# A change to a kernel

A Trainium2 kernel in raw Bass. Each change is traced through the code before it is run; then its result is given, and at the end why.

## The inputs

From the reference program:

~~~python
kernel_name = 'mk_flamingo_gated_d2_seqx_r8_421dc9'
~~~

The reference program's inputs, by name, type and shape:

~~~text
x: float32 [4, 256, 256]
ctx_1024: float32 [4, 256, 128]
mask_BxS2_bf1: bool [4, 256]
g_xattn: float32 [2]
g_ffn: float32 [2]
L0_xattn_in_proj_w: float32 [256, 128]
L0_xattn_conv_w: float32 [256, 1, 4]
L0_xattn_conv_b: float32 [256]
L0_xattn_x_proj_w: float32 [40, 256]
L0_xattn_dt_proj_w: float32 [256, 8]
L0_xattn_dt_proj_b: float32 [256]
L0_xattn_A_log: float32 [256, 16]
L0_xattn_D: float32 [256]
L0_ffn_gate_w: float32 [64, 256]
L0_ffn_wg: float32 [64, 256, 96]
L0_ffn_wu: float32 [64, 256, 96]
L0_ffn_wd: float32 [64, 96, 256]
L1_xattn_Wq: float32 [256, 2048]
L1_xattn_Wk: float32 [128, 1024]
L1_xattn_Wv: float32 [128, 1024]
L1_xattn_Wo: float32 [2048, 256]
L1_ffn_w1: float32 [1024, 256]
L1_ffn_b1: float32 [1024]
L1_ffn_ln_g: float32 [1024]
L1_ffn_ln_b: float32 [1024]
L1_ffn_w2: float32 [256, 1024]
L1_ffn_b2: float32 [256]
~~~

## The kernel

This version passes the check below. Parts that the changes do not touch are left out, as marked.

~~~python
from contextlib import ExitStack
import concourse.bass as bass
from concourse import mybir
ALU = mybir.AluOpType
ACT = mybir.ActivationFunctionType
AX = mybir.AxisListType
F32 = mybir.dt.float32
F32R = mybir.dt.float32r
BF16 = mybir.dt.bfloat16
I32 = mybir.dt.int32
U32 = mybir.dt.uint32
U8 = mybir.dt.uint8
P = 128
class Chain:
    def __init__(self, engine, sem):
        self.engine, self.sem, self.base, self.n = engine, sem, 0, 0
    def step(self, ins):
        self.n += 1
        ins.then_inc(self.sem, 1)
    def wait(self, back=0):
        self.engine.wait_ge(self.sem, self.base + self.n - back)
    def link(self, ins):
        self.step(ins)
        self.wait()
B, L, H, DM = 4, 256, 256, 128
NT = B * L // P
NS, NCONV, DTR = 16, 4, 8
DT = H // P
E, K, CAP, I = 64, 8, 64, 96
# ... lines 30 to 34 left out
MAGIC = 12582912.0
GROUP = 4
RING = 4
NG = E // GROUP
ROW = H + E
PAD = NCONV - 1
MASKED = -1e30
def build_program(nc, t, out):
    with ExitStack() as ctx:
        mamba_scope = ExitStack()
        def sb(name, shape, dt=F32, scope=ctx):
            return scope.enter_context(nc.sbuf_tensor(name, shape, dt))
        def sem(name):
            return ctx.enter_context(nc.semaphore(name))
        ps = ctx.enter_context(nc.psum_tensor("ps", [P, 8, 512], F32))
# ... lines 50 to 53 left out
        ones = sb("ones", [P, P])
        onesb = sb("onesb", [P, P], BF16)
        before = sb("before", [P, P], BF16)
        mhalf = sb("mhalf", [P, 8])
# ... lines 58 to 61 left out
        gates = sb("gates", [P, 4])
        wtop = sb("wtop", [P, 4])
        tg = sb("tg", [P, 4])
        stats = sb("stats", [P, NT, 6])
        mv = sb("mv", [P, NT, 2])
        ve = sb("ve", [P, NT])
        rstd = sb("rstd", [P, NT])
        idx_x = sb("idx_x", [P, NG * 2], I32)
        idx_g = sb("idx_g", [P, NT * K], I32)
        mbias = sb("mbias", [P, B, L], BF16)
        alive = sb("alive", [P, B])
        wgu = sb("wgu", [P, RING, 2, GROUP, 2 * I])
        wdn = sb("wdn", [P, RING, GROUP, H])
        gwT = sb("gwT", [P, 2, E])
        pexp = sb("pexp", [P, NT, E])
        top8 = sb("top8", [P, NT, K])
        ebuf = sb("ebuf", [P, 8 * H])
        hT = sb("hT", [I, 2, 2 * P])
# ... lines 80 to 83 left out
        tokens = ebuf[0:E, 5 * H + 2 * CAP:5 * H + 3 * CAP]
        def msb(name, shape, dt=F32):
            return sb(name, shape, dt, mamba_scope)
        nmax = msb("nmax", [P, 4])
        lsub = msb("lsub", [P, 4, E])
        left = msb("left", [P, 4, E])
# ... lines 90 to 96 stand in the diff
        u = msb("u", [P, DT, B * L])
        dtv = msb("dtv", [P, DT, B * L])
        du = msb("du", [P, DT, B * L])
        sz = msb("sz", [P, NT, L])
        nmr = msb("nmr", [P, NT])
        split = msb("split", [P, B * L], BF16)
        picks = msb("picks", [P, 32], BF16)
        sel = msb("sel", [P, 2 * NS, P], BF16)
        dbu = msb("dbu", [P, 4, 512])
        brow = msb("brow", [P, 2, 512])
        hc = msb("hc", [P, 2, 512])
        hst = msb("hst", [P, 4, 512])
        mk8 = msb("mk8", [P, B, L], U8)
        gw_nat = msb("gw_nat", [E, H])
        win = msb("win", [P, DT, DM])
        xpw = msb("xpw", [DTR + 2 * NS, H])
        xpT = msb("xpT", [P, DT, P])
        dtwT = msb("dtwT", [P, H])
        wink = msb("wink", [P, DT, NCONV, DM])
        zeros = msb("zeros", [1, ROW])
        winT = msb("winT", [P, DT, NCONV, P])
        rest = msb("rest", [P, B * L])
        dtlow = msb("dtlow", [P, B * L])
        sp = [msb(f"sp{k}", [P, B * L]) for k in range(4)]
# ... lines 121 to 185 left out
        spare_act = sb("spare_act", [P, 2])
# ... lines 187 to 223 left out
        d_ctx, d_mask, d_win, d_small, d_x = sem("d_ctx"), sem("d_mask"), sem("d_win"), sem("d_small"), sem("d_x")
        d_zero, d_kv, d_qo, d_ffn = sem("d_zero"), sem("d_kv"), sem("d_qo"), sem("d_ffn")
        d_w = [sem(f"d_w{k}") for k in range(RING)]
        down_landed = ((d_ctx, 16), (d_mask, 16), (d_x, 16), (d_win, 32))
        more_landed = (d_zero, 32)
        d_rows = sem("d_rows")
        consts_ready, zeros_ready = sem("consts_ready"), sem("zeros_ready")
        wink_ready = sem("wink_ready")
        ctxT_in_psum, winT_in_psum, smallT_in_psum = sem("ctxT_in_psum"), sem("winT_in_psum"), sem("smallT_in_psum")
        ctxT_ready, winT_ready, smallT_ready = sem("ctxT_ready"), sem("winT_ready"), sem("smallT_ready")
        conv_done, u_ready = sem("conv_done"), sem("u_ready")
# ... lines 235 to 241 stand in the diff
        ve_ready, rstd_ready = sem("ve_ready"), sem("rstd_ready")
        nmr_ready, tg_ready = sem("nmr_ready"), sem("tg_ready")
        b_spread, c_spread, b_copied = sem("b_spread"), sem("c_spread"), sem("b_copied")
        da_ready, pool_dbu = sem("da_ready"), sem("pool_dbu")
# ... lines 246 to 260 left out
        wternT_in_psum, wternT_ready, mask_ready = sem("wternT_in_psum"), sem("wternT_ready"), sem("mask_ready")
# ... lines 262 to 291 left out
        def bank(k):
            return ps[:, k, :]
        def cols(ap, a, b):
            return ap[:, a:b]
        @block.sync
        def _(sp_):
            dma = sp_.dma_start
            dma(ctx_tm[:], t["ctx_1024"].rearrange("b (c p) d -> p (b c) d", p=P)).then_inc(d_ctx, 16)
# ... lines 300 to 314 stand in the diff
            sp_.wait_ge(zeros_ready, 1)
            dma(xrows[B * L:B * L + 1], zeros[:]).then_inc(d_zero, 16)
            dma(eout[SLOTS:SLOTS + 1], zeros[:, 0:H]).then_inc(d_zero, 16)
            def gate_up_load(g):
                slot = gate_up_slot(g)
                if g == RING:
                    sp_.wait_ge(wqT_in_psum, NKV)
                elif RING < g < NG - 1:
                    sp_.wait_ge(gu_done, g - RING + (g > 2 * RING))
                for k, name in enumerate(("L0_ffn_wg", "L0_ffn_wu")):
                    dma(gate_up_weights(slot)[:, k],
                        t[name][g * GROUP:g * GROUP + GROUP].rearrange("e (p j) i -> p e (j i)", j=2))\
                        .then_inc(d_w[slot] if slot < RING else (d_ffn, more_landed[0])[slot - RING], 16)
            def down_load(g):
                slot = g % RING if g < NG - 1 else RING
                if RING <= g < NG - 1:
                    sp_.wait_ge(down_done, g - RING + 1)
                dma(down_weights(slot)[0:I], t["L0_ffn_wd"][g * GROUP:g * GROUP + GROUP].rearrange("e i h -> i e h"))\
                    .then_inc(d_w[slot] if g < RING else down_landed[slot][0] if slot < RING else d_ffn, 16)
            for g in range(RING):
                gate_up_load(g)
# ... lines 336 to 342 stand in the diff
            dma(wq[:], t["L1_xattn_Wq"].rearrange("(j p) n -> p j n", p=P)).then_inc(d_qo, 16)
            dma(wo[:], t["L1_xattn_Wo"].rearrange("(h p) n -> p h n", p=P)).then_inc(d_qo, 16)
            gate_up_load(NG - 1)
            down_load(NG - 1)
            for hb in range(2):
                sp_.wait_ge(xn_ready, 4 * hb + 4)
                dma(xrows[512 * hb:512 * hb + 512, 0:H].rearrange("(c p) h -> p c h", p=P),
                    xn[:, 4 * hb:4 * hb + 4, :]).then_inc(d_rows, 16)
                sp_.wait_ge(chosen_ready, 2 * hb + 2)
                dma(xrows[512 * hb:512 * hb + 512, H:].rearrange("(c p) e -> p c e", p=P),
                    share[:, 4 * hb:4 * hb + 4, :]).then_inc(d_rows, 16)
            sp_.wait_ge(mn_done, NKV)
            sp_.wait_ge(d_ffn, 48)
            dma(w1, t["L1_ffn_w1"].rearrange("(c p) h -> p c h", p=P)).then_inc(d_ffn, 16)
            dma(w2, t["L1_ffn_w2"].rearrange("(c p) n -> p c n", p=P)).then_inc(d_ffn, 16)
            def put(g):
                sp_.wait_ge(eo_ready, g + 1)
                dma(eout[2 * P * g:2 * P * g + 2 * P].rearrange("(q p) h -> p q h", p=P), eo[:, g % 2])\
# ... lines 361 to 371 left out
            sp_.wait_ge(down_done, NG)
            sp_.wait_ge(combined, 2)
            for dst, name in ((b1v, "L1_ffn_b1"), (lng, "L1_ffn_ln_g"), (lnb, "L1_ffn_ln_b"), (b2v, "L1_ffn_b2")):
                dma(dst, t[name].partition_broadcast(P)).then_inc(d_kv, 16)
            out_rows = out.rearrange("b (c p) h -> b p c h", p=P)
            for b in range(B):
                if b + 1 < B:
                    sp_.wait_ge(f_out, b + 1)
                    dma(out_rows[b], yb).then_inc(d_out, 16)
            for k in range(2):
                sp_.wait_ge(f_out, B + k)
                dma(out_rows[B - 1][:, k], yb[:, k]).then_inc(d_out, 16)
            sp_.wait_ge(d_out, 16 * B + 16)
            for k in range(2):
                sp_.wait_ge(d_eo[k], 16 * (NG // 2))
            sp_.wait_ge(d_zero, 32)
        @block.gpsimd
        def _(pool):
            chain = Chain(pool, pool_steps)
            nc.gpsimd.memset(ident[:], 0.0).then_inc(pool_steps, 1)
            nc.gpsimd.memset(ones[:], 1.0).then_inc(pool_steps, 1)
# ... lines 393 to 395 left out
            chain.wait()
            chain.link(nc.gpsimd.affine_select(out=ident[:], in_=ident[:], compare_op=ALU.not_equal, fill=1.0, base=0,
                                               pattern=[[-1, P]], channel_multiplier=1))
            nc.gpsimd.tensor_copy(identb[:], ident[:]).then_inc(consts_ready, 1)
            nc.gpsimd.affine_select(out=before[:], in_=onesb[:], compare_op=ALU.is_gt, fill=0.0, base=0,
                                    pattern=[[1, P]], channel_multiplier=-1).then_inc(consts_ready, 1)
            nc.gpsimd.memset(mhalf[:], -0.5).then_inc(consts_ready, 1)
            for part in (0, 64, 96):
                chain.link(nc.gpsimd.affine_select(out=picks[:], in_=picks[:], compare_op=ALU.not_equal, fill=1.0,
                                                   base=-part, pattern=[[-1, 32]], channel_multiplier=1))
            nc.gpsimd.tensor_copy(sel[:], picks[:].unsqueeze(2).to_broadcast([P, 32, P])).then_inc(sel_ready, 1)
            nc.gpsimd.iota(claim, [[-1, B * L // 2]], base=B * L, channel_multiplier=0,
                           allow_small_or_imprecise_dtypes=True).then_inc(consts_ready, 1)
# ... lines 409 to 414 stand in the diff
                wait_count(pool, scanned, i - 3)
                nc.gpsimd.tensor_tensor(dbu[:, j, :], du[:, j % 2, 512 * hb:512 * hb + 512], brow[:, j // 2, :],
                                        ALU.mult).then_inc(pool_dbu, 1)
            def root(hb):
                pool.wait_ge(ve_ready, 2 + hb)
                nc.gpsimd.tensor_tensor(rstd[:, 4 * hb:4 * hb + 4], ve[:, 4 * hb:4 * hb + 4], mhalf[:, 0:4],
                                        ALU.pow).then_inc(rstd_ready, 1)
            def scale_out():
                pool.wait_ge(y_read, 1)
                for d in range(DT):
# ... lines 425 to 427 left out
            def normal_rows(c):
                pool.wait_ge(rstd_ready, 2)
                nc.gpsimd.tensor_scalar(xn[:, c, :], x[:, c, :], mv[:, c, 0:1], rstd[:, c:c + 1],
                                        ALU.subtract, ALU.mult).then_inc(xn_ready, 1)
            for j in range(4):
                if j < 2:
                    pool.wait_ge(du_ready, j + 1)
                drive(0, 0, j)
            with pool.Fori(1, NS // 2) as m:
                for j in range(4):
                    drive(0, m, j)
            for n in range(NS):
# ... lines 440 to 453 left out
            nc.gpsimd.iota(iota_e, [[1, E]], base=0, channel_multiplier=0, allow_small_or_imprecise_dtypes=True)\
                .then_inc(consts_ready, 1)
            nc.gpsimd.iota(iota_slot, [[CAP, E]], base=0, channel_multiplier=0, allow_small_or_imprecise_dtypes=True)\
                .then_inc(consts_ready, 1)
            nc.gpsimd.iota(iota_tok, [[1, L]], base=0, channel_multiplier=0, allow_small_or_imprecise_dtypes=True)\
                .then_inc(consts_ready, 1)
# ... lines 460 to 553 left out
            tail_root(1, 0, 1)
            tail_root(1, 1, 0)
            tail_root(1, 1, 1)
        @block.scalar
# ... lines 558 to 563 stand in the diff
                A(ctxT[:, 2 * k:2 * k + 2, PAD:], bank(k).rearrange("p (b l) -> p b l", b=2), ACT.Copy)\
                    .then_inc(ctxT_ready, 1)
            act.wait_ge(winT_in_psum, 1)
            A(winT[:, 1, 0, :], bank(4)[:, 0:P], ACT.Copy).then_inc(winT_ready, 1)
# ... lines 568 to 576 stand in the diff
                  bias=convb[:, 1:2]).then_inc(u_ready, 1)
                act.wait_ge(conv_done, hb + 1)
# ... lines 579 to 601 stand in the diff
                wait_count(act, scanned, i - 1)
                if isinstance(i, int) and i < 2:
                    act.wait_ge(dt_ready, i + 1)
                A(bank(d).rearrange("p (b l) -> p b l", b=2)[:, :, 1:],
                  dtv[:, d, 512 * hb:512 * hb + 512].rearrange("p (b l) -> p b l", b=2)[:, :, 1:],
                  ACT.Exp, scale=amat[:, d, bass.ds(2 * m + j // 2, 1)]).then_inc(da_ready, 1)
            def copy_b(hb, m, k):
                act.wait_ge(b_spread, 16 * hb + 2 * m + k + 1)
                wait_count(act, pool_dbu, 32 * hb + 2 * (2 * m + k) - 2)
                A(brow[:, k, :], bank(4), ACT.Copy).then_inc(b_copied, 1)
            def decays(hb, m):
                for j in range(4):
                    decay(hb, m, j)
                    if j % 2:
                        copy_b(hb, m + 1, j // 2)
            def rows_turned(hb, k):
                act.wait_ge(xnT_in_psum, 2 * hb + k + 1)
                A(dtv[:, k, 512 * hb:512 * hb + 512], bank(6 + k if hb else 5), ACT.Copy).then_inc(xnT_ready, 1)
            def exps_of(hb):
                act.wait_ge(lsub_ready, hb + 1)
                A(pexp[:, 4 * hb:4 * hb + 4, :], lsub[:], ACT.Exp).then_inc(pexp_ready, 1)
            def take_folded(n):
                g, k = n % NKV, 1 - n // NKV
                act.wait_ge(mn_done, n + 1)
                A((mqk, nvo)[k][0][:, 2 * g:2 * g + 2].rearrange("p a b c -> p (a b c)" if k == 0 else "p a b -> p (a b)"),
                  bank((n + 2) % 4), ACT.Copy)
# ... lines 628 to 635 stand in the diff
                hb, m, k = n // NS, n % NS // 2, n % 2
                for j in (2 * k, 2 * k + 1):
                    decay(hb, m, j)
                if n + 2 < 2 * NS:
                    copy_b((n + 2) // NS, (n + 2) % NS // 2, k)
                if n == NS + 10:
                    rows_turned(0, 0)
                if n == NS + 12:
                    rows_turned(0, 1)
                if n == NS + 15:
                    exps_of(0)
            for n, k in enumerate((2, 3, 0, 1)):
                act.wait_ge(kvT_in_psum, n + 1)
                dst = (wkT, wvT)[k // 2]
                A(dst[:, 4 * (k % 2):4 * (k % 2) + 4, :].rearrange("p a b -> p (a b)"), bank(k), ACT.Copy)\
# ... lines 651 to 661 left out
            A(pos, bank(4).rearrange("p (c e) -> p c e", c=NT), ACT.Copy).then_inc(pos_ready, 1)
            def turned_wq(g):
# ... lines 664 to 666 left out
                A(wqT[:, g % 2].rearrange("p a b -> p (a b)"), bank(6 + g % 2), ACT.Copy).then_inc(wqT_ready, 1)
# ... lines 668 to 672 left out
            def turn(g):
                act.wait_ge(xeT_in_psum, g + 1)
                wait_count(act, gu_done, g - 1)
                A(xeT[:, g % 2].rearrange("p q k c -> p (q k c)"), bank(g % 2), ACT.Copy).then_inc(xeT_ready, 1)
# ... lines 677 to 681 left out
            def turned_rows(g):
                act.wait_ge(turned_h, g + 1)
                wait_count(act, down_done, g - 1)
                A(hT[:, g % 2, :], ps[0:I, 6, 0:2 * P], ACT.Copy).then_inc(hT_ready, 1)
# ... lines 686 to 694 left out
            for k in range(4):
                act.wait_ge(wternT_in_psum, k + 1)
                dst = w1T[:, k, :] if k < 2 else w2T[:, 4 * k - 8:4 * k - 4, :].rearrange("p a b -> p (a b)")
                A(dst, bank((k + 1) % 4).bitcast(BF16), ACT.Copy).then_inc(wternT_ready, 1)
            def context_high(b):
                wait_count(act, s_done, NH * (b - 1))
                A(cT[0][:, b % 2], ctxT[:, b, PAD:], ACT.Copy).then_inc(c_hi, 1)
            def context_rows(b):
                wait_count(act, av_done, NH * (b - 1))
                A(cS[:, b % 2], ctx_tm[:, 2 * b:2 * b + 2, :], ACT.Copy, scale=alive[:, b:b + 1]).then_inc(rows_ready, 1)
            def norm_high(b):
                act.wait_ge(xnT3_in_psum, b + 1)
                A(xnT3[0][:, b % 2].rearrange("p a b -> p (a b)"), bank(2), ACT.Copy).then_inc(xnT3_hi, 1)
            def q_high(b, h):
# ... lines 709 to 711 left out
                A(qT[0][:, h % 2], bank(0)[:, 0:L], ACT.Copy).then_inc(q_hi, 1)
            def exps(b, h):
# ... lines 714 to 716 left out
                for tt in range(2):
                    last = A(pr[:, h % 2, tt, :], sneg[:, h % 2, tt, :], ACT.Exp, scale=-1.0,
                             bias=smin[:, h % 2, tt:tt + 1], accum_out=psum_[:, h % 2, tt:tt + 1])
                last.then_inc(p_exp, 1)
            def turned_p(b, h):
# ... lines 722 to 724 left out
                A(pT[:, h % 2].rearrange("p a b -> p (a b)"), bank(4), ACT.Copy).then_inc(pT_ready, 1)
            def o_high(b, h):
# ... lines 727 to 729 left out
                A(oT[0][:, h % 2], bank(3 + 2 * (h % 2))[:, 0:L], ACT.Copy).then_inc(o_hi, 1)
            def preload(at, function):
                A(spare_act[:, at:at + 1], mhalf[:, 0:1], function)
            def turned(f):
                act.wait_ge(f_qT_in_psum, f + 1)
                A(xqT, bank(2).bitcast(BF16)[:, 0:2 * H], ACT.Copy).then_inc(f_qT, 1)
            def silu(f, k):
                act.wait_ge(f_h, 2 * f + k + 1)
                A(hbuf[:, k, :], hbuf[:, k, :], ACT.Silu).then_inc(f_silu, 1)
# ... lines 739 to 750 left out
            def turned_hidden(f, k):
                act.wait_ge(f_hqT_in_psum, 2 * f + k + 1)
                A(hqT[:, FI * k:FI * k + FI], bank(7 - 5 * k).bitcast(BF16), ACT.Copy).then_inc(f_hqT, 1)
            def tail_turned(k):
                act.wait_ge(f_qT_in_psum, B + k)
                A(xqT[:, H * k:H * k + H], bank(k).bitcast(BF16)[:, 0:H], ACT.Copy).then_inc(f_qT, 1)
            def tail_silu(k, n):
                act.wait_ge(f_h, 2 * B - 2 + 2 * k + n + 1)
                part = hbuf[:, k, 512 * n:512 * n + 512]
                A(part, part, ACT.Silu).then_inc(f_silu, 1)
# ... lines 761 to 767 left out
            def tail_deviation():
                act.wait_ge(f_mean, B)
                A(squared, hbuf[:, 1, :], ACT.Square, bias=fmean[:, 1:2], accum_out=fdev[:, 1:2]).then_inc(f_act, 1)
# ... lines 771 to 774 left out
            def tail_rounded(k, n):
                act.wait_ge(f_scaled, 2 * B - 2 + 2 * k + n + 1)
                A(hq[:, FI * k + 512 * n:FI * k + 512 * n + 512], hbuf[:, k, 512 * n:512 * n + 512], ACT.Copy,
                  bias=-MAGIC).then_inc(f_hq, 1)
            def tail_turned_hidden(k, n):
                act.wait_ge(f_hqT_in_psum, 2 * B - 2 + 2 * k + n + 1)
                A(hqT[:, FI * k + 512 * n:FI * k + 512 * n + 512],
                  bank((7 - 5 * n, 3 + n)[k]).bitcast(BF16)[:, 0:512], ACT.Copy).then_inc(f_hqT, 1)
# ... lines 783 to 866 left out
        def _(pe):
            pe.wait_ge(consts_ready, 1)
# ... lines 869 to 879 left out
            for hb in range(2):
                pe.wait_ge(ctxT_ready, hb + 1)
                pe.wait_ge(winT_ready, 1)
                pe.matmul(bank(2 + hb), winT[:, 1, 0, :], ctxT[:, 2 * hb:2 * hb + 2, PAD:], start=True, stop=True)\
                    .then_inc(in_done, 1)
            def conv(hb):
                pe.wait_ge(winT_ready, 2)
                for k in range(NCONV):
# ... lines 888 to 894 stand in the diff
                pe.transpose(ps[:, 4, n_x * d:n_x * d + n_x], xpw[:, P * d:P * d + P], ident[0:n_x, 0:n_x])
            for d in range(DT):
                pe.transpose(ps[0:DTR, 5, P * d:P * d + P], dtw[:, d, :], ident[:])
# ... lines 898 to 903 stand in the diff
                for d in (1, 0):
                    pe.wait_ge(u_ready, 2 * hb + 2 - d)
# ... lines 906 to 920 stand in the diff
            def spread_b(hb, m, k):
                wait_count(pe, b_copied, 16 * hb + 2 * m + k)
                spread(hb, 2 * m + k, 4, b_spread)
            def spread_c(hb, m, k):
                spread(hb, NS + 2 * m + k, 6 + k, c_spread)
            def add_pair(hb, m, k):
                if hb and isinstance(m, int) and m + k == 0:
                    pe.wait_ge(y_read, 1)
                for j in (2 * k, 2 * k + 1):
                    i = 32 * hb + 4 * m + j
                    pe.wait_ge(hc_ready, i + 1)
                    pe.matmul(bank(2 + j % 2), ident[:], hc[:, j % 2, :], start=(isinstance(m, int) and m + k == 0),
                              stop=(isinstance(m, int) and m + k == NS // 2)).then_inc(y_added, 1)
            def turn_out(hb, b):
# ... lines 935 to 939 left out
                else:
                    pe.wait_ge(b_copied, 2 * NS)
                for lt in range(2):
                    for d in range(DT):
# ... lines 944 to 964 left out
            def turn_chosen(hb):
                pe.wait_ge(consts_ready, 2)
# ... lines 967 to 1130 left out
            for g in range(NG + 3):
# ... lines 1132 to 1135 left out
                if g == 0:
                    pe.wait_ge(wabs_ready, 1)
                    pe.matmul(ps[:, 7, 0:2], ones[:], wabs[:], start=True, stop=True).then_inc(summed, 1)
# ... lines 1139 to 1193 left out
            def values(b, h):
# ... lines 1195 to 1285 left out
            for slot in range(NH * B + 9):
# ... lines 1287 to 1294 left out
                if 4 <= slot < NH * B + 4:
                    values((slot - 4) // NH, (slot - 4) % NH)
# ... lines 1297 to 1325 left out
            tail_out(1)
        @block.vector
        def _(dve):
            V = nc.vector
# ... lines 1330 to 1337 stand in the diff
            last.then_inc(wink_ready, 1)
            def taps(hb, between):
                dve.wait_ge(in_done, hb + 1)
                found = bank(2 + hb).rearrange("p (b l) -> p b l", b=2)
                total = du[:, 1, 512 * hb:512 * hb + 512].rearrange("p (b l) -> p b l", b=2)
                chain.link(V.tensor_scalar(total, found, convw[:, 1, PAD:PAD + 1], None, ALU.mult))
                between()
                for k in range(PAD - 1, 0, -1):
                    back = PAD - k
                    chain.link(V.scalar_tensor_tensor(total[:, :, back:], found[:, :, 0:L - back], convw[:, 1, k:k + 1],
                                                      total[:, :, back:], ALU.mult, ALU.add))
                V.scalar_tensor_tensor(total[:, :, PAD:], found[:, :, 0:L - PAD], convw[:, 1, 0:1],
                                       total[:, :, PAD:], ALU.mult, ALU.add).then_inc(taps_done, 1)
            def nothing():
                return
# ... lines 1353 to 1359 stand in the diff
            chain.wait()
            for c in range(NT):
# ... lines 1362 to 1398 stand in the diff
            chain.wait()
# ... lines 1400 to 1407 stand in the diff
                dve.wait_ge(u_ready, 4)
                dve.wait_ge(dt_ready, d + 1)
                V.tensor_tensor(du[:, d], dtv[:, d], u[:, d], ALU.mult).then_inc(du_ready, 1)
            def scan(hb, m, j):
# ... lines 1412 to 1430 left out
            def sum_up(hb):
                dve.wait_ge(y_added, 32 * (hb + 1))
                for d in range(DT):
                    part = u[:, d, 512 * hb:512 * hb + 512]
                    last = V.scalar_tensor_tensor(part, part, dskip[:, d:d + 1], bank(2 + d), ALU.mult, ALU.add)
                last.then_inc(y_read, 1)
            def add_scan(hb, b):
                dve.wait_ge(yT_ready, 2 * hb + b + 1)
                dve.wait_ge(tg_ready, 1)
                part = x[:, 4 * hb + 2 * b:4 * hb + 2 * b + 2, :].rearrange("p c h -> p (c h)")
                V.scalar_tensor_tensor(part, bank(4 + b if hb else 5), tg[:, 0:1], part, ALU.mult, ALU.add)\
                    .then_inc(x1_ready, 1)
            def spread_stats(hb):
# ... lines 1444 to 1446 left out
                chain.wait()
                for c in range(4 * hb, 4 * hb + 4):
                    chain.step(V.bn_aggr(mv[:, c, :], stats[:, c, :]))
                chain.wait()
# ... lines 1451 to 1458 left out
            def choose(hb):
# ... lines 1460 to 1462 left out
                chain.wait()
                for c in range(4):
                    chain.step(V.match_replace(left[:, c, :], top8[:, 4 * hb + c, :], pexp[:, 4 * hb + c, :], -1.0))
                chain.wait()
# ... lines 1467 to 1474 left out
            def claim_tokens(hb):
                dve.wait_ge(chosenT_in_psum, hb + 1)
                dve.wait_ge(consts_ready, 4)
# ... lines 1478 to 1519 left out
            for c in range(4, NT):
                V.tensor_scalar(xn[:, c, :], x[:, c, :], mv[:, c, 0:1], rstd[:, c:c + 1],
                                ALU.subtract, ALU.mult).then_inc(xn_ready, 1)
# ... lines 1523 to 1538 left out
            V.tensor_scalar(idx_x[:], ps[:, 0, 0:E // 2], -1.0, float(B * L), ALU.mult, ALU.add).then_inc(idx_x_ready, 1)
            V.tensor_scalar(slot_tok, ps[:, 0, 0:E // 2], -1.0, float(B * L), ALU.mult, ALU.add).then_inc(idx_x_ready, 1)
# ... lines 1541 to 1545 left out
            def choice_slots():
                dve.wait_ge(pos_ready, 2)
                dve.wait_ge(consts_ready, 6)
# ... lines 1549 to 1551 left out
            def slots_of(c):
                chain.wait()
# ... lines 1554 to 1558 left out
            def choice_indices():
                chain.wait()
# ... lines 1561 to 1573 left out
            def ternary(k, step):
                flat = (w1.rearrange("p a h -> p (a h)"), w2.rearrange("p a b -> p (a b)"))[k]
                chain.wait()
# ... lines 1577 to 1582 left out
            def folded_low(k):
                dve.wait_ge(mn_copied, 2 * NKV)
                span = slice(NH // 2 * (k % 2), NH // 2 * (k % 2) + NH // 2)
                high, low = (d[:, span].rearrange("p a b c -> p (a b c)" if k < 2 else "p a b -> p (a b)")
                             for d in (mqk, nvo)[k // 2])
                full = folded[k // 2][:, span].rearrange("p a b -> p (a b)")
                V.tensor_tensor(low, full, high.bitcast(F32), ALU.subtract).then_inc(mn_low, 1)
# ... lines 1590 to 1594 left out
            def slot_shares(g):
                dve.wait_ge(d_xe[g % RING], 32 * (g // RING + 1))
                for e in range(2):
                    rows = slice(CAP * e, CAP * e + CAP)
                    for q in range(2):
                        at = H + GROUP * g + 2 * q + e
                        chain.step(V.tensor_copy(slot_share[rows, g % RING, q:q + 1], xe[rows, g % RING, q, at:at + 1]))
# ... lines 1602 to 1608 left out
            def take_out(g):
                dve.wait_ge(down_done, g + 1)
                wait_count(dve, d_eo[g % 2], 16 * (g // 2))
                chain.wait()
                for q in range(2):
                    last = V.tensor_scalar(eo[:, g % 2, q, :], ps[:, 4 + g % 2, H * q:H * q + H],
# ... lines 1615 to 1620 stand in the diff
                slot_shares(g)
                gated(g)
            for g in range(NG):
# ... lines 1624 to 1685 left out
            def low(dst, src, hi, s):
                V.tensor_tensor(dst, src, hi.bitcast(F32), ALU.subtract).then_inc(s, 1)
# ... lines 1688 to 1720 left out
            def add_attention(b):
                dve.wait_ge(o_added, NH * b + NH)
                pair = x[:, 2 * b:2 * b + 2, :].rearrange("p a h -> p (a h)")
                V.scalar_tensor_tensor(pair, bank(6), tg[:, 1:2], pair, ALU.mult, ALU.add).then_inc(x3_ready, 1)
            def steps_of(s, per, b, done=0):
                n = [done]
                def step(ins):
                    n[0] += 1
                    assert n[0] <= per
                    ins.then_inc(s, 1)
# ... lines 1731 to 1766 left out
            def front_round(f):
# ... lines 1768 to 1775 left out
                V.tensor_scalar(xq, xf.rearrange("p a h -> p (a h)"), MAGIC, None, ALU.subtract).then_inc(f_q, 1)
# ... lines 1777 to 1832 left out
                def step(ins):
                    ins.then_inc(s, 1)
                    tail_step[which] += 1
# ... lines 1836 to 1858 left out
            def tail_norm(k):
# ... lines 1860 to 1863 left out
                V.tensor_scalar(xf[:, k, :], x[:, 2 * B - 2 + k, :], mv[:, 2 + k, 0:1], frt[:, 0, one],
                                ALU.subtract, ALU.mult).then_inc(f_front, 1)
# ... lines 1866 to 1871 left out
            def tail_round(k):
# ... lines 1873 to 1878 left out
                V.tensor_scalar(xq[:, H * k:H * k + H], xf[:, k, :], MAGIC, None, ALU.subtract).then_inc(f_q, 1)
# ... lines 1880 to 1945 left out
            dve.wait_ge(mask_ready, 1)
# ... lines 1947 to 2098 left out
~~~

## The check

Each version is built for the chip and then run in the instruction-level simulator with its race detector on. The run must end, and the outputs must be finite and agree with the reference within bounds. A version can fail by a data race, a semaphore race, a deadlock, NaN or inf, wrong values, a read of memory that it has not written, or a refusal by the build. The simulator fills memory that was never written with NaN and refuses most reads of bytes that still belong to an earlier tile.

## Change 1, to the kernel above

~~~diff
--- before.py
+++ after.py
@@ -90,7 +90,6 @@
         convw = msb("convw", [P, DT, NCONV])
         convb = msb("convb", [P, DT])
         dtw = msb("dtw", [P, DT, DTR])
-        dtb = msb("dtb", [P, DT])
         alog = msb("alog", [P, DT, NS])
         amat = msb("amat", [P, DT, NS])
         dskip = msb("dskip", [P, DT])
@@ -235,7 +234,7 @@
         in_done, taps_done = sem("in_done"), sem("taps_done")
         xdbl_done, split_high = sem("xdbl_done"), sem("split_high")
         dtlow_ready, split_ready = sem("dtlow_ready"), sem("split_ready")
-        sp_relu, du_ready = sem("sp_relu"), sem("du_ready")
+        du_ready = sem("du_ready")
         dtraw_done, sp_exp, sp_u, sp_ln, dt_ready = (sem("dtraw_done"), sem("sp_exp"), sem("sp_u"), sem("sp_ln"),
                                                      sem("dt_ready"))
         sel_ready, a_exp, a_ready = sem("sel_ready"), sem("a_exp"), sem("a_ready")
@@ -300,15 +299,6 @@
             with nc.allow_non_contiguous_dma(reason="a few hundred values"):
                 dma(win[:], t["L0_xattn_in_proj_w"].rearrange("(t p) d -> p t d", p=P)).then_inc(d_win, 16)
                 dma(convw[:], t["L0_xattn_conv_w"].rearrange("(t p) a k -> p t (a k)", p=P)).then_inc(d_win, 16)
-                dma(xpw[:], t["L0_xattn_x_proj_w"]).then_inc(d_small, 16)
-                dma(dtw[:], t["L0_xattn_dt_proj_w"].rearrange("(t p) r -> p t r", p=P)).then_inc(d_small, 16)
-                dma(gw_nat[:], t["L0_ffn_gate_w"]).then_inc(d_small, 16)
-                dma(convb[:], t["L0_xattn_conv_b"].rearrange("(t p) -> p t", p=P)).then_inc(d_small, 16)
-                dma(dtb[:], t["L0_xattn_dt_proj_b"].rearrange("(t p) -> p t", p=P)).then_inc(d_small, 16)
-                dma(dskip[:], t["L0_xattn_D"].rearrange("(t p) -> p t", p=P)).then_inc(d_small, 16)
-                dma(alog[:], t["L0_xattn_A_log"].rearrange("(t p) n -> p t n", p=P)).then_inc(d_small, 16)
-                dma(gates[:, 0:2], t["g_xattn"].partition_broadcast(P)).then_inc(d_small, 16)
-                dma(gates[:, 2:4], t["g_ffn"].partition_broadcast(P)).then_inc(d_small, 16)
             dma(x[:], t["x"].rearrange("b (c p) h -> p (b c) h", p=P)).then_inc(d_x, 16)
             dma(mk8[:].rearrange("p b l -> p (b l)"),
                 t["mask"].rearrange("b l -> (b l)").partition_broadcast(P)).then_inc(d_mask, 16)
@@ -336,7 +326,7 @@
                 down_load(g)
             sp_.wait_ge(d_zero, 32)
             sp_.wait_ge(dt_ready, 2)
-            sp_.wait_ge(split_ready, 1)
+            sp_.wait_ge(split_ready, 2)
             sp_.wait_ge(mask_ready, 1)
             dma(wk, t["L1_xattn_Wk"]).then_inc(d_kv, 16)
             dma(wvv, t["L1_xattn_Wv"]).then_inc(d_kv, 16)
@@ -409,6 +399,8 @@
             pool.wait_ge(consts_ready, 3)
             pool.wait_ge(ve_ready, 1)
             nc.gpsimd.tensor_tensor(rstd[:], ve[:], mhalf[:], ALU.pow).then_inc(rstd_ready, 1)
+            pool.wait_ge(d_mask, 16)
+            nc.gpsimd.tensor_scalar(mbias[:], mk8[:], -1.0, -MASKED, ALU.add, ALU.mult).then_inc(mask_ready, 1)
             def drive(hb, m, j):
                 i = 32 * hb + 4 * m + j
                 pool.wait_ge(b_copied, 16 * hb + 2 * m + j // 2 + 1)
@@ -558,6 +550,18 @@
         def _(act):
             chain = Chain(act, act_steps)
             A = nc.scalar.activation
+            small_dma = act.dma_start
+            with nc.allow_non_contiguous_dma(reason="a few hundred values"):
+                small_dma(xpw[:], t["L0_xattn_x_proj_w"]).then_inc(d_small, 16)
+                small_dma(dtw[:], t["L0_xattn_dt_proj_w"].rearrange("(t p) r -> p t r", p=P)).then_inc(d_small, 16)
+                small_dma(gw_nat[:], t["L0_ffn_gate_w"]).then_inc(d_small, 16)
+                small_dma(alog[:], t["L0_xattn_A_log"].rearrange("(t p) n -> p t n", p=P)).then_inc(d_small, 16)
+                small_dma(gates[:, 0:2], t["g_xattn"].partition_broadcast(P)).then_inc(d_small, 16)
+                small_dma(gates[:, 2:4], t["g_ffn"].partition_broadcast(P)).then_inc(d_small, 16)
+                small_dma(convb[:], t["L0_xattn_conv_b"].rearrange("(t p) -> p t", p=P)).then_inc(d_small, 16)
+                small_dma(dtwT[32 + DTR:33 + DTR, :], t["L0_xattn_dt_proj_b"].rearrange("(o n) -> o n", o=1))\
+                    .then_inc(d_small, 16)
+                small_dma(dskip[:], t["L0_xattn_D"].rearrange("(t p) -> p t", p=P)).then_inc(d_small, 16)
             act.wait_ge(zeros_ready, 2)
             for k in range(2):
                 act.wait_ge(ctxT_in_psum, k + 1)
@@ -568,9 +572,25 @@
             act.wait_ge(winT_in_psum, 2)
             A(winT[:, 0], bank(5).rearrange("p (k e) -> p k e", k=NCONV), ACT.Copy).then_inc(winT_ready, 1)
             act.wait_ge(d_small, 144)
+            A(amat[:], alog[:], ACT.Exp).then_inc(a_exp, 1)
+            A(tg[:], gates[:], ACT.Tanh).then_inc(tg_ready, 1)
+            act.wait_ge(smallT_in_psum, 1)
+            act.wait_ge(zeros_ready, 3)
+            n_x = DTR + 2 * NS
+            small = ps[:, 4, 0:DT * n_x].rearrange("p (d r) -> p d r", d=DT)
+            for at in (0, 64, 96):
+                A(xpT[:, :, at:at + 2 * NS], small[:, :, DTR:], ACT.Copy)
+            A(xpT[:, :, 32:32 + DTR], small[:, :, 0:DTR], ACT.Copy)
+            A(dtwT[32:32 + DTR, :], ps[0:DTR, 5, 0:H], ACT.Copy)
+            A(gwT[:], ps[:, 6, 0:2 * E].rearrange("p (d e) -> p d e", d=2), ACT.Copy).then_inc(smallT_ready, 1)
+            act.wait_ge(consts_ready, 3)
+            A(spare_act[:, 0:1], mhalf[:, 0:1], ACT.Silu)
             def gate_rows(hb):
                 for c in range(4 * hb, 4 * hb + 4):
                     A(sz[:, c, :], x[:, c, :], ACT.Silu, scale=rstd[:, c:c + 1], bias=nmr[:, c:c + 1])
+            def high_rows(hb):
+                act.wait_ge(dtlow_ready, hb + 1)
+                A(split[:, 512 * hb:512 * hb + 512], bank(4 + hb), ACT.Copy).then_inc(split_high, 1)
             for hb in range(2):
                 act.wait_ge(taps_done, hb + 1)
                 A(u[:, 1, 512 * hb:512 * hb + 512], du[:, 1, 512 * hb:512 * hb + 512], ACT.Silu,
@@ -579,23 +599,21 @@
                 A(u[:, 0, 512 * hb:512 * hb + 512], bank(hb), ACT.Silu, bias=convb[:, 0:1]).then_inc(u_ready, 1)
                 act.wait_ge(nmr_ready, 1)
                 act.wait_ge(rstd_ready, 1)
-                gate_rows(hb)
-            act.wait_ge(xdbl_done, 2)
-            xdbl = ps[:, 4:6, :].rearrange("p a b -> p (a b)")
-            for rows in (slice(64, 128), slice(0, 32)):
-                A(split[rows, :], xdbl[rows, :], ACT.Copy).then_inc(split_high, 1)
-            A(tg[:], gates[:], ACT.Tanh).then_inc(tg_ready, 1)
-            A(amat[:], alog[:], ACT.Exp).then_inc(a_exp, 1)
+                if hb == 0:
+                    gate_rows(0)
+            high_rows(0)
+            gate_rows(1)
+            high_rows(1)
+            A(spare_act[:, 1:2], mhalf[:, 0:1], ACT.Exp)
             for d in range(DT):
-                act.wait_ge(dtraw_done, 2 * d + 2)
-                chain.link(A(sp[2 * d][:], ps[:, 2 * d:2 * d + 2, :].rearrange("p a b -> p (a b)"), ACT.Abs,
-                             bias=dtb[:, d:d + 1]))
+                act.wait_ge(dtraw_done, d + 3)
+                chain.link(A(sp[2 * d][:], ps[:, 2 * d:2 * d + 2, :].rearrange("p a b -> p (a b)"), ACT.Abs))
                 A(sp[2 * d + 1][:], sp[2 * d][:], ACT.Exp, scale=-1.0).then_inc(sp_exp, 1)
+            A(spare_act[:, 1:2], ones[:, 0:1], ACT.Ln)
             for d in range(DT):
                 act.wait_ge(sp_u, d + 1)
                 A(dtv[:, d], sp[2 * d][:], ACT.Ln).then_inc(sp_ln, 1)
-                A((rest, dtlow)[d][:], ps[:, 2 * d:2 * d + 2, :].rearrange("p a b -> p (a b)"), ACT.Relu,
-                  bias=dtb[:, d:d + 1]).then_inc(sp_relu, 1)
+            A(spare_act[:, 0:1], mhalf[:, 0:1], ACT.Exp)
             act.wait_ge(a_ready, 3)
             def decay(hb, m, j):
                 i, d = 32 * hb + 4 * m + j, j % 2
@@ -628,8 +646,13 @@
                 A(folded[k][:, 2 * g:2 * g + 2].rearrange("p a b -> p (a b)"), bank((n + 2) % 4), ACT.Copy)\
                     .then_inc(mn_copied, 1)
             copy_b(0, 0, 0)
+            decay(0, 0, 0)
             copy_b(0, 0, 1)
-            decays(0, 0)
+            decay(0, 0, 1)
+            copy_b(0, 1, 0)
+            decay(0, 0, 2)
+            decay(0, 0, 3)
+            copy_b(0, 1, 1)
             with act.Fori(1, NS // 2 - 1) as m:
                 decays(0, m)
             for n in range(2 * NS // 2 - 2, 2 * NS):
@@ -888,7 +911,7 @@
                     last = pe.matmul(bank(hb), winT[:, 0, k, :], ctxT[:, 2 * hb:2 * hb + 2, k:k + L],
                                      start=(k == 0), stop=(k == NCONV - 1))
                 last.then_inc(conv_done, 1)
-            conv(0)
+            pe.wait_ge(winT_ready, 2)
             pe.wait_ge(d_small, 144)
             n_x = DTR + 2 * NS
             for d in range(DT):
@@ -898,6 +921,7 @@
             for d in range(2):
                 last = pe.transpose(ps[:, 6, E * d:E * d + E], gw_nat[:, P * d:P * d + P], ident[0:E, 0:E])
             last.then_inc(smallT_in_psum, 1)
+            conv(0)
             conv(1)
             pe.wait_ge(smallT_ready, 1)
             for hb in range(2):
@@ -906,15 +930,15 @@
                     last = pe.matmul(bank(4 + hb), xpT[:, d, :], u[:, d, 512 * hb:512 * hb + 512],
                                      start=(d == 1), stop=(d == 0))
                 last.then_inc(xdbl_done, 1)
-            pe.wait_ge(u_ready, 4)
-            for d in range(DT):
-                for hb in range(2):
-                    pe.wait_ge(dtlow_ready, hb + 1)
-                    pe.matmul(bank(2 * d + hb), dtwT[32:32 + DTR, P * d:P * d + P],
-                              dtlow[32:32 + DTR, 512 * hb:512 * hb + 512], start=True, stop=True)\
+            for hb in range(2):
+                pe.wait_ge(u_ready, 2 * hb + 2)
+                pe.wait_ge(dtlow_ready, hb + 1)
+                for d in range(DT):
+                    pe.matmul(bank(2 * d + hb), dtwT[32:33 + DTR, P * d:P * d + P],
+                              dtlow[32:33 + DTR, 512 * hb:512 * hb + 512], start=True, stop=True)\
                         .then_inc(dtraw_done, 1)
             pe.wait_ge(sel_ready, 1)
-            pe.wait_ge(split_ready, 1)
+            pe.wait_ge(split_ready, 2)
             def spread(hb, row, to, s):
                 pick = sel[:, bass.ds(row, 1), :].rearrange("p a m -> p (a m)")
                 pe.matmul(bank(to), pick, split[:, 512 * hb:512 * hb + 512], start=True, stop=True).then_inc(s, 1)
@@ -1330,8 +1354,8 @@
             chain = Chain(dve, dve_steps)
             V.memset(zeros[:], 0.0).then_inc(zeros_ready, 1)
             V.memset(ctxT[:, :, 0:PAD], 0.0).then_inc(zeros_ready, 1)
-            chain.step(V.memset(xpT[:], 0.0))
-            chain.step(V.memset(split[32:64, :], 0.0))
+            V.memset(xpT[:], 0.0).then_inc(zeros_ready, 1)
+            chain.step(V.memset(dtlow[32:64, :], 1.0))
             dve.wait_ge(d_win, 32)
             for k in range(NCONV):
                 last = V.tensor_scalar(wink[:, 0, k, :], win[:, 0, :], convw[:, 0, k:k + 1], None, ALU.mult)
@@ -1353,7 +1377,6 @@
             def means_out():
                 dve.wait_ge(rstd_ready, 1)
                 V.scalar_tensor_tensor(nmr[:], mv[:, :, 0], -1.0, rstd[:], ALU.mult, ALU.mult).then_inc(nmr_ready, 1)
-            taps(0, nothing)
             dve.wait_ge(d_x, 16)
             for c in range(NT):
                 chain.step(V.bn_stats(stats[:, c, :], x[:, c, :]))
@@ -1362,37 +1385,33 @@
                 chain.step(V.bn_aggr(mv[:, c, :], stats[:, c, :]))
             chain.wait()
             V.tensor_scalar(ve[:], mv[:, :, 1], EPS, None, ALU.add).then_inc(ve_ready, 1)
-            chain.wait()
-            dve.wait_ge(smallT_in_psum, 1)
-            n_x = DTR + 2 * NS
-            small = ps[:, 4, 0:DT * n_x].rearrange("p (d r) -> p d r", d=DT)
-            for at in (0, 64, 96):
-                V.tensor_copy(xpT[:, :, at:at + 2 * NS], small[:, :, DTR:])
-            V.tensor_copy(xpT[:, :, 32:32 + DTR], small[:, :, 0:DTR])
-            V.tensor_copy(dtwT[32:32 + DTR, :], ps[0:DTR, 5, 0:H])
-            V.tensor_copy(gwT[:], ps[:, 6, 0:2 * E].rearrange("p (d e) -> p d e", d=2)).then_inc(smallT_ready, 1)
-            taps(1, means_out)
+            taps(0, means_out)
+            taps(1, nothing)
             dve.wait_ge(d_small, 144)
-            xdbl = ps[:, 4:6, :].rearrange("p a b -> p (a b)")
-            for hb in range(2):
+            def take_low(hb):
                 dve.wait_ge(xdbl_done, hb + 1)
                 V.tensor_copy(dtlow[32:32 + DTR, 512 * hb:512 * hb + 512], bank(4 + hb)[32:32 + DTR, :])\
                     .then_inc(dtlow_ready, 1)
-            dve.wait_ge(d_mask, 16)
-            chain.link(V.tensor_copy(mbias[:], mk8[:]))
-            chain.link(V.tensor_reduce(alive[:], mbias[:], AX.X, ALU.max))
-            V.tensor_scalar(mbias[:], mbias[:], -1.0, -MASKED, ALU.add, ALU.mult).then_inc(mask_ready, 1)
-            dve.wait_ge(split_high, 2)
-            chain.link(V.tensor_tensor(rest[64:128, :], xdbl[64:128, :], split[64:128, :], ALU.subtract))
-            chain.link(V.tensor_copy(split[64:128, :], rest[64:128, :]))
-            chain.link(V.tensor_tensor(rest[96:128, :], rest[96:128, :], split[96:128, :], ALU.subtract))
-            V.tensor_copy(split[96:128, :], rest[96:128, :]).then_inc(split_ready, 1)
+            def second_part(hb):
+                span = slice(512 * hb, 512 * hb + 512)
+                dve.wait_ge(split_high, hb + 1)
+                chain.link(V.tensor_tensor(rest[64:128, span], bank(4 + hb)[64:128, :], split[64:128, span], ALU.subtract))
+                chain.link(V.tensor_copy(split[64:128, span], rest[64:128, span]))
+            def third_part(hb):
+                span = slice(512 * hb, 512 * hb + 512)
+                chain.link(V.tensor_tensor(rest[96:128, span], rest[96:128, span], split[96:128, span], ALU.subtract))
+                V.tensor_copy(split[96:128, span], rest[96:128, span]).then_inc(split_ready, 1)
+            take_low(0)
             dve.wait_ge(a_exp, 1)
             V.tensor_scalar(amat[:], amat[:], -1.0, None, ALU.mult).then_inc(a_ready, 1)
+            second_part(0)
+            take_low(1)
+            third_part(0)
+            second_part(1)
+            third_part(1)
             for d in range(DT):
                 dve.wait_ge(sp_exp, d + 1)
                 V.tensor_scalar(sp[2 * d][:], sp[2 * d + 1][:], 1.0, None, ALU.add).then_inc(sp_u, 1)
-            for d in range(DT):
                 dve.wait_ge(sp_u, d + 1)
                 chain.step(V.scalar_tensor_tensor(sp[2 * d + 1][:], sp[2 * d][:], -1.0, sp[2 * d + 1][:],
                                                   ALU.add, ALU.subtract))
@@ -1400,8 +1419,8 @@
             for d in range(DT):
                 dve.wait_ge(sp_ln, d + 1)
                 chain.link(V.tensor_tensor(dtv[:, d], dtv[:, d], sp[2 * d + 1][:], ALU.subtract))
-                dve.wait_ge(sp_relu, d + 1)
-                V.tensor_tensor(dtv[:, d], dtv[:, d], (rest, dtlow)[d][:], ALU.add).then_inc(dt_ready, 1)
+                V.scalar_tensor_tensor(dtv[:, d], ps[:, 2 * d:2 * d + 2, :].rearrange("p a b -> p (a b)"), 0.0, dtv[:, d],
+                                       ALU.max, ALU.add).then_inc(dt_ready, 1)
                 if d == 0:
                     for k in range(2):
                         V.memset(bank(k).rearrange("p (b l) -> p b l", b=2)[:, :, 0:1], 0.0).then_inc(a_ready, 1)
@@ -1615,6 +1634,9 @@
                                            slot_share[:, g % RING, q:q + 1], None, ALU.mult)
                 last.then_inc(eo_ready, 1)
             weight_sums()
+            dve.wait_ge(mask_ready, 1)
+            chain.link(V.tensor_reduce(alive[:], mbias[:], AX.X, ALU.max))
+            chain.step(V.tensor_scalar(alive[:], alive[:], -1.0, None, ALU.is_ge))
             dve.wait_ge(d_rows, 64)
             dve.wait_ge(consts_ready, 7)
             for g in range(2):
~~~

### Trace

1. Hunks in order:
 - `dtb` and `sp_relu` go.
 - The nine `d_small` DMAs move from sync to scalar, and the dt bias now lands in `dtwT[40:41]`.
 - Sync waits `split_ready` 2 instead of 1.
 - Pool builds `mbias` and increments `mask_ready`.
 - Scalar takes over the small PSUM evacuations (banks 4, 5, 6), the early Exp and Tanh, the `spare_act` table warmers, `high_rows(hb)`, a biasless Abs and a reordered first `copy_b`/`decay`.
 - PE issues the small transposes before `conv(0)`, and dt matmuls with nine rows, hb outermost.
 - Vector: memset of `xpT` on `zeros_ready`, `dtlow[32:64]` set to 1.0, stats before taps, per-half split, max fused into dt, `alive` after `weight_sums()`.

2. `d_small`: does 144 still fit? The DMAs are xpw, dtw, gw_nat, alog, two gates, convb, the bias row and dskip: 9 × 16 = 144. Scalar, PE and vector all wait for the whole sum, so partial completions are never used. convb, gates and alog are read by scalar after its wait, and dskip by vector after `dve.wait_ge(d_small, 144)`. Scalar issues them before its first wait, so they cannot be held up. Plain copies from ACT are HWDGE and involve no cast.

3. Bias row. `dtwT[32:40]` is written by scalar and row 40 by DMA, so the partitions are disjoint. PE reads `dtwT[32:33 + DTR]` = rows 32..40 after `smallT_ready` and `d_small`. The moving rows are `dtlow[32:41]`: rows 32..39 come from `take_low`, and row 40 keeps 1.0 from the memset. Is memset before `take_low` ordered? The memset is a `chain.step`, and the `chain.wait()` after bn_stats covers it. K = 9 from partition 32 stays inside one 32-row strip. Column P*d+p of the row equals the old `(t p)` layout, so the bias values match.

4. xpT. The memset is the third `zeros_ready` increment, all three from vector. Scalar waits 3 before writing columns 0, 64, 96 (+32) and 32..39. Columns 40..63 stay zero, so xdbl rows 40..63 are zero. The removed `split[32:64]` memset is replaced by a copy of all 128 rows; rows 32..39 hold finite dt values, and `picks` selects only from 0, 64 and 96, so those rows meet zeros.

5. Small transposes before conv. They write banks 4, 5, 6. Banks 4 and 5 held winT results that scalar evacuated, and the new `pe.wait_ge(winT_ready, 2)` closes that. Scalar then waits `smallT_in_psum` 1, which PE reaches without conv. Scalar needs `conv_done` only later. No cycle. xdbl into banks 4 and 5 follows `smallT_ready`, incremented by the last of scalar's in-order copies.

6. Vector order. Stats need `d_x`; ve gives `ve_ready`, pool gives rstd, and `taps(0, means_out)` waits `rstd_ready` 1 and increments `nmr_ready`. Scalar's hb=0 needs `taps_done` 1, `conv_done` 1 and `nmr_ready` 1, all reachable. mv was settled by the chain wait before ve.

7. Split, PSUM bank by bank. Half 0: `take_low(0)` reads bank 4, then `dtlow_ready` 1 frees `high_rows(0)`, then `split_high` 1 frees `second_part(0)`. Half 1: vector reads bank 5 in `take_low(1)`, scalar follows at `dtlow_ready` 2, and `second_part(1)` waits `split_high` 2. While vector reads bank 4 in `second_part(0)`, scalar is on SBUF rows or waits; PE may write bank 5. Never do two engines share a bank. Deadlock? `take_low(1)` needs `xdbl_done` 2, from `u_ready` 4, which scalar reaches before `high_rows(0)`. PE's `spread` reuses bank 4 after `split_ready` 2, when both halves' readers are finished.

8. dt matmuls. Increments: hb0 d0 = 1, hb0 d1 = 2, hb1 d0 = 3, hb1 d1 = 4. Scalar waits d+3: 3 for banks 0, 1 and 4 for banks 2, 3. Correct. Overwriting bank hb needs scalar's Silu read (`u_ready` 2hb+2), and bank 2+hb needs taps' read, which precedes `taps_done` and so that Silu.

9. Softplus. Vector adds max(ps, 0) to ln(1+e) minus its correction, with one PSUM input. Vector's overwrite of `sp[2d]` follows `sp_exp` d+1. After d=0 it memsets columns of banks 0, 1 right behind its own read. Could that write overtake the read? The Trainium skill's Vector page warns of stale reads after writes, not of this direction; it describes the next op as held until the pipe empties, except for unheld ones that start earlier, and the queue is strict FIFO. The read streams ahead of the write. Scalar's decay into bank 0 waits `a_ready` 3 and `dt_ready` 1, so it cannot hit the read. Vector's d=1 read is of banks 2, 3, and PE's `add_pair` there needs hc, which follows later scans.

10. Reuse by `wk`/`wvv`: sync waits `dt_ready` 2, `split_ready` 2, `mask_ready` 1. These cover sp, dtlow (PE's reads precede `dtraw_done`), rest and split's last writes, and mk8's new reader on pool. The overlay map itself is left out.

11. Mask. (m−1)·1e30 gives 0 or −1e30 as before. Pool waits `d_mask` 16; `d_mask` is reused by `down_load(5)`, which sync issues after its `mask_ready` wait. `alive` = max(mbias) ≥ −1 gives 1 or 0, the old value. The reduce is linked before the compare. Scalar's reader `context_rows` belongs to attention; its call site is left out, but scalar's expert work takes `turned_h`, which needs vector's `gated(g)`, after `alive` in program order.

12. Warmers. mhalf is covered by `consts_ready` 3 and ones by pool's chain wait before ident. Does `spare_act` share bytes with a mamba buffer? Its allocation follows omitted lines, so this stays unknown. It is never read in the printed lines.

13. First decays. Only `decay(0, 0, 0)` moves ahead of `copy_b(0, 0, 1)`. It needs `dt_ready` 1 and `a_ready` 3, neither of which depends on `b_copied` 2. `copy_b(0, 1, 0)` needs `pool_dbu` 2, which drives 0 and 1 supply from `b_copied` 1 and `du_ready`.

14. No fault follows from the printed lines. The riskiest new access is vector reading banks 0..3 for the max; `dt_ready` and `a_ready` 3 close it. The remaining doubt is the placement of `spare_act`. A pass is expected.

Verdict before the run: it passes the check (chance of passing: 80 in 100).

### Result

The version read memory that it had not written, or went out of bounds.

~~~text
RuntimeError: Attempt to read data for sbuf tensor dtlow (id: 65) accessed memory that's potentially conflicting with
  - spare_act (line 46, 
~~~

## Trying a fix

Step 12 left the placement of `spare_act` open; the message, cut after "line 46, ", settles it. A read of `dtlow` (id 65) met bytes that `spare_act` also owns; line 46 is probably the allocation helper. `dtlow` lives in `mamba_scope`, while `spare_act` is allocated after the mamba tensors, likely once their bytes are released. The four new warmers, the `A(spare_act[...])` lines with Silu, Exp, Ln and Exp, write it during the mamba phase, while `dtlow` is still needed by `take_low` and the dt matmuls. One repair is a warmer target with bytes of its own throughout. Moving the allocation ahead of the first `msb` cures all four and `preload`, and adds no tensor.

~~~diff
--- before.py
+++ after.py
@@ -83,4 +83,5 @@
         lists = ebuf[:, 5 * H:5 * H + 2 * CAP]
         tokens = ebuf[0:E, 5 * H + 2 * CAP:5 * H + 3 * CAP]
+        spare_act = sb("spare_act", [P, 2])
         def msb(name, shape, dt=F32):
             return sb(name, shape, dt, mamba_scope)
@@ -183,5 +184,4 @@
         spare = sb("spare", [P, 2])
         spare_pool = sb("spare_pool", [P, 2])
-        spare_act = sb("spare_act", [P, 2])
         ve3 = sb("ve3", [P, 2])
         rstd3 = sb("rstd3", [P, 2])
~~~

Allocated in `ctx` before any mamba tensor, `spare_act` shares no byte with `dtlow`, and only scalar touches it. The later total stays the same, and the mamba region regains the width that `dtb` gave up. Later tensors placed ahead of the old allocation move by that width, so an overlay in the left-out lines could meet a new neighbour. A hidden second fault is the larger risk; a pass is still likelier. Chance of passing: 70 in 100.

The patched version failed with a data race.

~~~text
RaceCondition: Single-core race (core 0)
WRITE(ps) without proper synchronization with prior op READ(ps) which is DVE instruction #51, but this WRITE is only synchronized with DVE instructions through #50.
Prior Instruction I-5872 : DVE TensorScalarPtr wait:S[dve_steps]>=32 out=[dt.float32@dtv_set:[[2048, 128], [1, 1024]]] in=[dt.float32@ps_set:[[4096, 128], [1, 1024]], 0, dt.float32@dtv_set:[[2048, 128], [1, 1024]]] op0=AluOpType.max reverse0=False op1=AluOpType.add reverse1=False apply_transpose=False is_tensor_scalar_addr=False is_scalar_tensor_tensor=True is_tensor_tensor_scan=False negate_second_output=False  update:S[dt_ready]++1
Current Instruction I-5873 : DVE Memset out=[dt.float32@ps_set:[[4096, 128], [256, 2]]] mode=Const constant=0  update:S[a_ready]++1
~~~

### A second try, on top of the first

The conflict over `spare_act` no longer shows; another fault behind it does, so the first patch was right but incomplete. The WRITE is I-5873, vector's `V.memset` of column 0 of each batch in bank 0 (`a_ready`). The READ is I-5872, DVE instruction #51, the new `V.scalar_tensor_tensor` with `ALU.max` over banks 0 and 1 (`dt_ready`). The write is synchronised only through #50, the linked subtraction behind `dve_steps` 32. Step 9 let queue order stand for completion. Before the change vector read `rest` there and scalar's Relu was the PSUM reader, which `sp_relu` closed. The cure is a wait for the read's own completion: `dt_ready` 1 under `if d == 0`, before both memsets. For d = 1 the printed `dve.wait_ge(dt_ready, d + 1)` already precedes `du`.

~~~diff
--- before.py
+++ after.py
@@ -1423,4 +1423,5 @@
                                        ALU.max, ALU.add).then_inc(dt_ready, 1)
                 if d == 0:
+                    dve.wait_ge(dt_ready, 1)
                     for k in range(2):
                         V.memset(bank(k).rearrange("p (b l) -> p b l", b=2)[:, :, 0:1], 0.0).then_inc(a_ready, 1)
~~~

Vector raises `dt_ready` to 1 with the very read that must end, so the wait orders both memsets and cannot deadlock. No count changes; the d = 1 increment comes later in the same queue. Scalar's decays still find `a_ready` 3. The other printed overwrites on vector are linked or wait on a semaphore. What remains is a fault after this point, in the overlays or in `alive`, which the run has not yet reached. Chance of passing: 77 in 100.

The patched version passed the check.

The run passes (it was not run on a chip): separate bytes for `spare_act` and the wait before the memsets cure both reported faults. The left-out overlays were not tested one by one. All of the change stays; vector now waits before the memsets. The first try's "while `dtlow` is still needed" holds for two warmers: Ln and the last Exp follow `dtraw_done` 4.

## Why change 1 failed

The first rule is the checker's: most reads are refused when another tensor's writes have since landed on their bytes. Before the change no printed line wrote `spare_act` while mamba tensors were live. A chip could be harmed too (not run): `take_low` rewrites only rows 32 to 39, so row 40 could hold silu(-0.5), about -0.19, for one token.

The second rule is the race detector's: a vector memset over bytes that an earlier vector instruction reads needs a wait or an explicit drain that covers that read's completion; `sp_relu` gave such a wait for scalar's read before.

The trace in hindsight. Step 12 asked the right question, "Does `spare_act` share bytes with a mamba buffer?", then left it unknown with "It is never read in the printed lines". Step 14 kept the placement as the remaining doubt, but its "No fault follows from the printed lines" was wrong. Its choice of the PSUM reads as the riskiest new access did meet the second fault, yet "`dt_ready` and `a_ready` 3 close it" does not hold for vector's own memset. Whether the scratch is read is beside the point; its writes land on bytes that others read.

The printed code pointed at the danger. A separate `mamba_scope` lets memory be reused, `spare_act` was declared after the `msb` tensors, and its only printed use before the change is `preload`. Step 10, in its account of the waits before the reuse by `wk`, already treated mamba space as reused. The exact address is not printed.

Step 3's "row 40 keeps 1.0 from the memset" does not reckon with the warmers' writes, which span all 128 partitions. Step 9 asked whether the memset "could overtake the read" and claimed too much in its answer: the Trainium skill's Vector page says that an instruction that is not held may start earlier, so FIFO issue alone does not settle a PSUM write behind a read. The detector asked for a wait there, and the patched version has it.

To carry over. When a change makes an existing scratch tensor be written earlier, check in which scope and in what order it was declared, and which live tensors its bytes overlay; a scratch that nobody reads still destroys what lies beneath it. When a read moves to the engine that next overwrites those bytes, queue order does not replace the wait that the old reader's semaphore gave.
